# Gated attention with fp8-rounded operands inside a multi-stage transformer block

A Trainium2 kernel in raw Bass, and a series of changes to it. Each change is traced through the code, then its result is given.

The attention stage runs sixteen steps, eight head groups times two token halves, and `all_steps` unrolls the first two and last two and loops over the rest. In step `h` the tensor engine projects four 128-token tiles into the `PROJ` banks, while attention for unit `u = h - 1` uses `S_BANK`, `PT_BANK` and `CAT_BANK`, and output products run for unit `h - 2`. The scalar engine takes squares, keys, exponentials and transposed probabilities; gpsimd takes the powers and the probability scaling; the vector engine normalises, shifts, rounds to fp8 through `y16` and `e16`, and adds outputs into `acc`. The next group's weights pass through spare banks in pieces and are split into high and low parts. Every engine has its own queue, and only counted semaphores such as `normed`, `cat_taken`, `catq_ready` and `out_ready` order one engine against another.

## The inputs

The reference program's inputs, by name, type and shape:

~~~text
x: float32 [16, 64, 256]
ctx_2048: float32 [16, 64, 256]
g_xattn: float32 [2]
g_ffn: float32 [2]
L0_xattn_ln_w: float32 [256]
L0_xattn_ln_b: float32 [256]
L0_xattn_wq: float32 [2048, 256]
L0_xattn_wq_scale: float32 []
L0_xattn_q_in_scale: float32 [256]
L0_xattn_wqx: float32 [2048, 256]
L0_xattn_wqx_scale: float32 []
L0_xattn_qx_in_scale: float32 [256]
L0_xattn_wk: float32 [1024, 256]
L0_xattn_wk_scale: float32 []
L0_xattn_k_in_scale: float32 [256]
L0_xattn_wv: float32 [1024, 256]
L0_xattn_wv_scale: float32 []
L0_xattn_v_in_scale: float32 [256]
L0_xattn_w_kv_x: float32 [2048, 256]
L0_xattn_qln_w: float32 [128]
L0_xattn_qln_b: float32 [128]
L0_xattn_kln_w: float32 [128]
L0_xattn_kln_b: float32 [128]
L0_xattn_qxln_w: float32 [128]
L0_xattn_qxln_b: float32 [128]
L0_xattn_kxln_w: float32 [128]
L0_xattn_kxln_b: float32 [128]
L0_xattn_wproj: float32 [256, 4096]
L0_xattn_proj_w_scale: float32 []
L0_xattn_proj_in_scale: float32 []
L0_xattn_proj_smooth: float32 [4096]
L0_ffn_router_w: float32 [32, 256]
L0_ffn_w_gate: float32 [32, 256, 96]
L0_ffn_w_up: float32 [32, 256, 96]
L0_ffn_w_down: float32 [32, 96, 256]
L1_xattn_gamma: float32 []
L1_ffn_gate_W_packed: int32 [2048, 128]
L1_ffn_gate_scales: float32 [2048, 8]
L1_ffn_up_W_packed: int32 [2048, 128]
L1_ffn_up_scales: float32 [2048, 8]
L1_ffn_down_W_packed: int32 [256, 1024]
L1_ffn_down_scales: float32 [256, 64]
~~~

## The kernel

This version passes the check below. Parts that the changes do not touch are left out, as marked.

~~~python
from contextlib import ExitStack
import numpy as np
import concourse.bass as bass
from concourse import mybir
ALU = mybir.AluOpType
ACT = mybir.ActivationFunctionType
AX = mybir.AxisListType
F32 = mybir.dt.float32
F32R = mybir.dt.float32r
BF16 = mybir.dt.bfloat16
U16 = mybir.dt.uint16
FP8 = mybir.dt.float8e4
I32 = mybir.dt.int32
P = 128
BATCH, SEQ, HID = 16, 64, 256
TOKENS = BATCH * SEQ
TILES = TOKENS // P
CH = HID // P
HEADS, GROUPS, HD = 16, 8, 128
HPG = HEADS // GROUPS
EPS = 1e-5
FP8_MAX = 448.0
V_LNW, V_LNB, V_IN, V_HLN, V_SMOOTH, V_SCALAR = 0, 2, 4, 12, 20, 52
S_WQ, S_WQX, S_WK, S_WV, S_PW, S_PI, S_GX0, S_GX1, S_GF0, S_GF1, S_GAMMA = range(V_SCALAR, V_SCALAR + 11)
N_VEC = V_SCALAR + 11
EXPERTS, EXPERT_ROWS = 32, 96
STEPS = 8
class Core:
    pass
def row_stats(nc, dve, x, stats, mv, stats_out, s0, ready=None):
    for f in range(2):
        for n in range(4 * f, 4 * f + 4):
            if ready is not None:
                dve.wait_ge(*ready(n))
            nc.vector.bn_stats(stats[:, n, :], x[:, n, :]).then_inc(stats_out, 1)
        for n in range(4 * f, 4 * f + 4):
            dve.wait_ge(stats_out, s0 + 4 * f + n + 1)
            nc.vector.bn_aggr(mv[:, n, :], stats[:, n, :]).then_inc(stats_out, 1)
def row_rstd(nc, pool, mv, rstd, half_neg, stats_in, s0, chain, c0):
    for f in range(2):
        cols = slice(4 * f, 4 * f + 4)
        pool.wait_ge(stats_in, s0 + 8 * f + 8)
        nc.gpsimd.tensor_scalar(rstd[:, cols], mv[:, cols, 1], 1.0, EPS, ALU.mult, ALU.add).then_inc(chain, 1)
        pool.wait_ge(chain, c0 + 2 * f + 1)
        nc.gpsimd.tensor_tensor(rstd[:, cols], rstd[:, cols], half_neg[:, cols], ALU.pow).then_inc(chain, 1)
def row_scale(nc, dve, x, h, mv, rstd, rstd_in, d0, done):
    for n in range(TILES):
        if n % 4 == 0:
            dve.wait_ge(rstd_in, d0 + 2 * (n // 4) + 2)
        nc.vector.tensor_scalar(h[:, n, :], x[:, n, :], mv[:, n, 0:1], rstd[:, n:n + 1],
                                ALU.subtract, ALU.mult).then_inc(done, 1)
def round_to_fp8(nc, chain, y, e, out):
    chain(nc.vector.tensor_scalar(y, y, -FP8_MAX, FP8_MAX, ALU.max, ALU.min))
    chain(nc.vector.tensor_scalar(e.bitcast(U16), y.bitcast(U16), 0x7F80, None, ALU.bitwise_and))
    chain(nc.vector.tensor_scalar(e, e, 2.0 ** -6, 24.0, ALU.max, ALU.mult))
    chain(nc.vector.tensor_tensor(y, y, e, ALU.add))
    chain(nc.vector.tensor_tensor(out, y, e, ALU.subtract))
def gated_attention(nc, k, a):
    x, ident, centre, vec, ps = k.x, k.ident, k.centre, k.vec, k.ps
    with ExitStack() as st:
        sb = lambda name, shape, dt: st.enter_context(nc.sbuf_tensor(name, shape, dt))
        sem = lambda name: st.enter_context(nc.semaphore(name))
# ... lines 63 to 76 left out
        NB = 8
# ... lines 78 to 80 left out
        wt_lo = sb("wt_lo", [P, 2, CH, NB * P], F32R)
        wp_hi = sb("wp_hi", [P, 2 * HPG, HID], F32R)
        wp_lo = sb("wp_lo", [P, 2 * HPG, HID], F32R)
        qT = sb("qT", [P, 2, BATCH, HPG, SEQ], F32)
        kT = sb("kT", [P, 2, TOKENS], F32)
        v_rows = sb("v_rows", [P, TILES, 2 * HD], F32)
        qn = sb("qn", [P, 2, 6, HD], F32)
        square = sb("square", [P, 6, HD], BF16)
        sumsq = sb("sumsq", [P, 2, 6], F32)
        rstd = sb("rstd6", [P, 2, 6], F32)
        mx = sb("mx", [P, 2, 8], F32)
        total = sb("total", [P, 2, 8], F32)
        probs = sb("probs", [P, 2, 8, SEQ], F32)
        pT = sb("pT", [P, 4, 2, P], F32)
        y16, e16 = scaled16[:, :, 0:HPG], power16[:, 0:HPG]
        catq = sb("catq", [P, 2, HPG, 512], F32R)
        acc = sb("acc", [P, TILES, HID], F32)
        names = ("x_in0", "x_in1", "c_in", "v_in", "ident_in", "centre_in", "stats_done", "row_std_done", "row_normed", "c_turned", "c_high",
                 "c_low", "params_ready", "rows_turned", "affine_done", "scaled", "x_round", "quantised",
                 "w_in", "wp_in", "wt_ready", "wt_hi_done", "wt_lo_done", "wp_ready", "wp_hi_done", "wp_lo_done",
                 "proj_ready", "sq_done", "rstd_step", "rstd_ready", "normed", "v_copied", "tq_ready", "tk_ready",
                 "tq_copied", "tk_copied", "scores_ready", "max_done", "shifted", "exp_done", "total_done",
                 "rtotal_done", "probs_ready", "pt_ready", "pt_copied", "pv_ready", "cat_taken", "round_step", "catq_ready",
                 "out_ready", "out_added", "setup", "acc_zeroed", "fin_step")
        s = {n: sem("g_" + n) for n in names}
        block = st.enter_context(nc.Block())
        PROJ, S_BANK, PT_BANK, CAT_BANK = 0, 4, 5, 6
        ROW_BANKS = (0, 1, 6, 7)
        def later(n):
            return not isinstance(n, int) or n > 0
        def all_steps(eng, step):
            step(0, 0, 0, attend=False, output=False)
            step(0, 0, 1, output=False)
            with eng.Fori(1, GROUPS - 1, 2) as g:
                step(g, 1, 0)
                step(g, 1, 1)
                step(g + 1, 0, 0)
                step(g + 1, 0, 1)
            step(GROUPS - 1, 1, 0, more=False)
            step(GROUPS - 1, 1, 1, more=False)
        @block.sync
        def _(sp):
            def load_rows(g):
                if later(4 * g):
                    sp.wait_ge(s["wt_ready"], 4 * g)
                for j, name in enumerate(("wq", "wqx")):
                    src = a[name].rearrange("(g h d) i -> g d h i", h=HPG, d=HD)
                    sp.dma_start(w_rows[:, HPG * j:HPG * j + HPG, :], src[g]).then_inc(s["w_in"], 16)
                for j, (name, part) in enumerate((("wk", 0), ("w_kv_x", 0), ("w_kv_x", 1), ("wv", 0))):
                    src = a[name].rearrange("(r g d) i -> r g d i", g=GROUPS, d=HD)[part]
                    sp.dma_start(w_rows[:, 4 + j, :], src[g]).then_inc(s["w_in"], 16)
            def load_output_rows(g):
                if later(2 * g):
                    sp.wait_ge(s["wp_ready"], 2 * g)
                for att in range(2):
                    src = a["wproj"].rearrange("(c o) (t g f) -> t g o c f", o=P, t=2, g=GROUPS)[att]
                    sp.dma_start(wp_rows[:, :, att, :], src[g]).then_inc(s["wp_in"], 16)
            x_rows = a["x"].rearrange("b s d -> (b s) d").rearrange("(n p) d -> p n d", p=P)
            for f in range(2):
                sp.dma_start(x[:, 4 * f:4 * f + 4, :], x_rows[:, 4 * f:4 * f + 4, :]).then_inc(s[f"x_in{f}"], 16)
            sp.dma_start(ident[:], a["ident"]).then_inc(s["ident_in"], 16)
            sp.dma_start(c_rows[:], a["ctx"].rearrange("b s d -> (b s) d").rearrange("(n p) d -> p n d", p=P)).then_inc(s["c_in"], 16)
            load_rows(0)
            load_output_rows(0)
            load_rows(1)
            with sp.Fori(1, GROUPS - 1) as g:
                load_output_rows(g)
                load_rows(g + 1)
            load_output_rows(GROUPS - 1)
        @block.tensor
        def _(pe):
# ... lines 152 to 161 left out
            def turn_output_weights(g, att, bank):
# ... lines 163 to 168 left out
                last.then_inc(s["wp_ready"], 1)
            def project(h, half, i, par):
                first, tokens = PROJ + 2 * (i % 2), slice((4 * half + i) * P, (4 * half + i) * P + P)
                if later(4 * h + i - 1):
                    pe.wait_ge(s["tq_copied"], 4 * h + i - 1)
                    pe.wait_ge(s["tk_copied"], 4 * h + i - 1)
                for bank, col, n, kind, wcol in ((0, 0, 256, 0, 0), (0, 256, 256, 1, 256), (1, 0, 128, 2, 512),
                                                 (1, 128, 256, None, 640), (1, 384, 128, 3, 896)):
                    if kind is None:
                        terms = [(ctx_hi, wt_hi[:, par]), (ctx_hi, wt_lo[:, par]), (ctx_lo, wt_hi[:, par])]
                    else:
                        terms = [(xq[:, kind], wt_hi[:, par]), (xq[:, kind], wt_lo[:, par])]
                    steps = [(c, l, w) for c in range(CH) for l, w in terms]
                    for j, (c, left, w) in enumerate(steps):
                        last = mm(ps[:, first + bank, col:col + n], left[:, c, tokens], w[:, c, wcol:wcol + n],
                                  start=(j == 0), stop=(j == len(steps) - 1))
                last.then_inc(s["proj_ready"], 1)
            def turn_tile(h, i):
                pe.wait_ge(s["normed"], 4 * h + i + 1)
                for j in range(4):
                    last = nc.tensor.transpose(ps[:, PROJ + 2 * (i % 2), j * P:j * P + P], qn[:, i % 2, j, :], ident[:])
                last.then_inc(s["tq_ready"], 1)
                for j in range(2):
                    last = nc.tensor.transpose(ps[:, PROJ + 2 * (i % 2) + 1, j * P:j * P + P], qn[:, i % 2, 4 + j, :], ident[:])
                last.then_inc(s["tk_ready"], 1)
            def scores(u, half, r):
# ... lines 195 to 203 left out
                last.then_inc(s["scores_ready"], 1)
            def turn_probs(u, half, r):
                pe.wait_ge(s["probs_ready"], 2 * u + r + 1)
                for pair in range(4):
                    last = nc.tensor.transpose(ps[:, PT_BANK, pair * P:pair * P + P],
                                               probs[:, r, 2 * pair:2 * pair + 2, :].rearrange("p b t -> p (b t)"), ident[:])
                last.then_inc(s["pt_ready"], 1)
            def values(u, half, r):
                pe.wait_ge(s["pt_copied"], 4 * u + 2 * r + 2)
                if r == 0:
                    pe.wait_ge(s["v_copied"], 4 * u + 4)
                    if later(2 * u):
                        pe.wait_ge(s["out_added"], 2 * u)
                for j in range(2):
                    if r == 1:
                        pe.wait_ge(s["cat_taken"], 4 * u + j + 1)
                    for q in range(2):
                        pair = 2 * j + q
                        col = (1 - r) * HD
                        last = mm(ps[:, CAT_BANK + j, q * 256:q * 256 + 256], v_rows[:, 4 * half + pair, col:col + HD],
                                  pT[:, pair].rearrange("p b m -> p (b m)"), start=True, stop=True)
                    last.then_inc(s["pv_ready"], 1)
            def outputs(v, g):
                pe.wait_ge(s["catq_ready"], 2 * v + 2)
                pe.wait_ge(s["wp_lo_done"], 2 * g + 2)
                for j in range(2):
                    for q in range(2):
                        t = 2 * j + q
                        steps = [(f, w) for f in range(2 * HPG) for w in (wp_hi, wp_lo)]
                        for n, (f, w) in enumerate(steps):
                            last = mm(ps[:, CAT_BANK + j, q * HID:q * HID + HID],
                                      catq[:, f // HPG, f % HPG, t * P:t * P + P], w[:, f, :],
                                      start=(n == 0), stop=(n == len(steps) - 1))
                    last.then_inc(s["out_ready"], 1)
            def step(g, par, half, attend=True, output=True, more=True):
                h = 2 * g + half
# ... lines 240 to 253 left out
                if attend:
                    if half == 0:
                        pe.wait_ge(s["wp_lo_done"], 2 * g)
                    elif more:
                        pe.wait_ge(s["wt_lo_done"], new + 3)
                    scores(u, uh, 0)
                project(h, half, 1, par)
                turn_tile(h, 0)
                if attend:
                    scores(u, uh, 1)
                if pieces[0]:
                    if attend and later(4 * u):
                        pe.wait_ge(s["pt_copied"], 4 * u)
                    pieces[0][0](PT_BANK)
                project(h, half, 2, par)
                turn_tile(h, 1)
                if output:
                    outputs(h - 2, g - 1)
                if attend:
                    if pieces[0]:
                        pe.wait_ge(s[pieces[0][1]], pieces[0][2])
                    turn_probs(u, uh, 0)
                if pieces[1]:
                    if attend:
                        pe.wait_ge(s["shifted"], 2 * u + 2)
                    pieces[1][0](S_BANK)
                project(h, half, 3, par)
                if attend:
                    values(u, uh, 0)
                    turn_probs(u, uh, 1)
                turn_tile(h, 2)
                if pieces[2]:
                    pe.wait_ge(s[pieces[1][1]], pieces[1][2])
                    pieces[2][0](S_BANK)
                if attend:
                    values(u, uh, 1)
                turn_tile(h, 3)
            pe.wait_ge(s["ident_in"], 16)
            pe.wait_ge(s["c_in"], 16)
            for j in range(2 * CH):
                half, c = divmod(j, CH)
                for t in range(4):
                    last = nc.tensor.transpose(ps[:, j, t * P:t * P + P], c_rows[:, half * 4 + t, c * P:c * P + P], ident[:])
                last.then_inc(s["c_turned"], 1)
            pe.wait_ge(s["centre_in"], 16)
            for j in range(4):
                turn_weights(0, j, 4 + j)
            for j in range(2 * CH):
                half, c = divmod(j, CH)
                pe.wait_ge(s["row_normed"], TILES + 4 * half + 4)
                if half == 0:
                    pe.wait_ge(s["c_low"], j + 1)
# ... lines 306 to 311 left out
            pe.wait_ge(s["c_low"], 2 * CH)
            pe.wait_ge(s["setup"], 1)
            all_steps(pe, step)
            u = 2 * GROUPS - 1
# ... lines 316 to 325 left out
        SCALED = (((0, 256, 0), (256, 256, 2)), ((0, 128, 4), (128, 256, None), (384, 128, 6)))
        @block.scalar
        def _(act):
# ... lines 329 to 339 left out
            def output_weights_high(g, j, bank):
                act.wait_ge(s["wp_ready"], 2 * g + j + 1)
                nc.scalar.copy(wp_hi[:, HPG * j:HPG * j + HPG, :].rearrange("p h o -> p (h o)"),
                               ps[:, bank, :]).then_inc(s["wp_hi_done"], 1)
            def squares(h, half, i):
                n = 4 * h + i
                act.wait_ge(s["proj_ready"], n + 1)
                if later(n - 1):
                    act.wait_ge(s["rstd_ready"], n - 1)
                if later(n):
                    act.wait_ge(s["sq_done"], n)
                for j in range(6):
                    bank = PROJ + 2 * (i % 2) + j // 4
                    last = nc.scalar.activation(square[:, j, :], ps[:, bank, (j % 4) * P:(j % 4) * P + P], ACT.Square,
                                                scale=float(HD) ** -0.5, accum_out=sumsq[:, i % 2, j:j + 1])
                last.then_inc(s["sq_done"], 1)
                nc.scalar.copy(v_rows[:, 4 * half + i, :], ps[:, PROJ + 2 * (i % 2) + 1, 256:512]).then_inc(s["v_copied"], 1)
            def keys(h, half, i):
                t = 4 * half + i
                act.wait_ge(s["tk_ready"], 4 * h + i + 1)
                for r in range(2):
                    last = nc.scalar.activation(kT[:, r, t * P:t * P + P], ps[:, PROJ + 2 * (i % 2) + 1, r * P:r * P + P],
                                                ACT.Identity, bias=vec[:, V_HLN + 5 + 2 * r:V_HLN + 6 + 2 * r],
                                                scale=vec[:, V_HLN + 4 + 2 * r:V_HLN + 5 + 2 * r])
                last.then_inc(s["tk_copied"], 1)
            def exponent(u, r):
                act.wait_ge(s["shifted"], 2 * u + r + 1)
                nc.scalar.activation(probs[:, r], probs[:, r], ACT.Exp, scale=float(HD) ** -0.5).then_inc(s["exp_done"], 1)
            def probs_out(u, r):
                act.wait_ge(s["pt_ready"], 2 * u + r + 1)
                if not (isinstance(u, int) and u == 0 and r == 0):
                    act.wait_ge(s["pv_ready"], 4 * u + 2 * r)
                for b in range(2):
                    rows = slice(64 * b, 64 * b + 64)
                    nc.scalar.copy(pT[rows, :, b, :], ps[rows, PT_BANK, :].rearrange("p (q m) -> p q m", q=4)
                                   ).then_inc(s["pt_copied"], 1)
            def step(g, par, half, attend=True, output=True, more=True):
                h = 2 * g + half
                u = h - 1
                def piece(n, bank):
                    if half == 0 or n == 0:
                        if more:
                            weights_high(g + 1, 1 - par, 3 * half + n, bank)
                    else:
                        output_weights_high(g, n - 1, bank)
                squares(h, half, 0)
                if attend:
                    exponent(u, 0)
                squares(h, half, 1)
                keys(h, half, 0)
                if attend:
                    exponent(u, 1)
                piece(0, PT_BANK)
                squares(h, half, 2)
                keys(h, half, 1)
                if attend:
                    probs_out(u, 0)
                piece(1, S_BANK)
                squares(h, half, 3)
                if attend:
                    probs_out(u, 1)
                keys(h, half, 2)
                piece(2, S_BANK)
                keys(h, half, 3)
            act.dma_start(vec[:], a["vec"]).then_inc(s["v_in"], 16)
            act.dma_start(centre[:], a["centre"]).then_inc(s["centre_in"], 16)
            act.wait_ge(s["v_in"], 16)
            nc.scalar.activation(k.gain[:, :], vec[:, S_GX0:S_GF1 + 1], ACT.Tanh)
            for j in range(2 * CH):
                half, c = divmod(j, CH)
                act.wait_ge(s["c_turned"], j + 1)
                nc.scalar.copy(ctx_hi[:, c, half * 512:half * 512 + 512], ps[:, j, :]).then_inc(s["c_high"], 1)
            act.wait_ge(s["params_ready"], 6)
            for j in range(4):
# ... lines 414 to 432 left out
            probs_out(u, 1)
        @block.gpsimd
        def _(pool):
            nc.gpsimd.memset(k.eps[:], EPS)
            nc.gpsimd.memset(k.half_neg[:], -0.5).then_inc(s["row_std_done"], 1)
            pool.wait_ge(s["row_std_done"], 1)
            row_rstd(nc, pool, mv, row_std, k.half_neg, s["stats_done"], 0, s["row_std_done"], 1)
            row_rstd(nc, pool, mv, row_std, k.half_neg, s["stats_done"], 2 * TILES, s["row_std_done"], 5)
            nc.gpsimd.memset(acc[:], 0.0).then_inc(s["acc_zeroed"], 1)
            nc.gpsimd.memset(pT[:], 0.0).then_inc(s["setup"], 1)
            def rstd_of(h, i):
                n = 4 * h + i
                pool.wait_ge(s["sq_done"], n + 1)
                if later(n - 1):
                    pool.wait_ge(s["normed"], n - 1)
                nc.gpsimd.tensor_tensor(rstd[:, i % 2, :], sumsq[:, i % 2, :], k.eps[:, 0:6], ALU.add
                                        ).then_inc(s["rstd_step"], 1)
                pool.wait_ge(s["rstd_step"], n + 1)
                nc.gpsimd.tensor_tensor(rstd[:, i % 2, :], rstd[:, i % 2, :], k.half_neg[:, 0:6], ALU.pow
                                        ).then_inc(s["rstd_ready"], 1)
            def normalise_probs(u, r):
                pool.wait_ge(s["rtotal_done"], 2 * u + r + 1)
                nc.gpsimd.tensor_tensor(probs[:, r], probs[:, r], total[:, r, :].unsqueeze(2).broadcast_to([P, 8, SEQ]),
                                        ALU.mult).then_inc(s["probs_ready"], 1)
            def step(g, par, half, attend=True, output=True, more=True):
                h = 2 * g + half
                rstd_of(h, 0)
# ... lines 460 to 471 left out
        def _(dve):
            def quantise_rows(j):
                half, c = divmod(j, CH)
                n = [0]
                def chain(ins):
                    n[0] += 1
                    if n[0] == 5:
                        ins.then_inc(s["quantised"], 1)
                    else:
                        ins.then_inc(s["x_round"], 1)
                        dve.wait_ge(s["x_round"], 4 * j + n[0])
                dve.wait_ge(s["scaled"], 4 * j + 4)
                if j > 0:
                    dve.wait_ge(s["quantised"], j)
                round_to_fp8(nc, chain, scaled16[:, j % 2], power16[:], xq[:, :, c, half * 512:half * 512 + 512])
            def weights_low(g, par, j, bank):
                c, half = divmod(j, 2)
                dve.wait_ge(s["wt_hi_done"], 4 * g + j + 1)
                for col, n, scale in SCALED[half]:
                    cols = slice(half * 512 + col, half * 512 + col + n)
                    dst, high, src = wt_lo[:, par, c, cols], wt_hi[:, par, c, cols].bitcast(F32), ps[:, bank, col:col + n]
                    if scale is None:
                        last = nc.vector.tensor_tensor(dst, src, high, ALU.subtract)
                    else:
                        last = nc.vector.scalar_tensor_tensor(dst, src, w_scale[:, scale + c:scale + c + 1], high,
                                                              ALU.mult, ALU.subtract)
                last.then_inc(s["wt_lo_done"], 1)
            def output_weights_low(g, j, bank):
                dve.wait_ge(s["wp_hi_done"], 2 * g + j + 1)
                nc.vector.tensor_tensor(wp_lo[:, HPG * j:HPG * j + HPG, :].rearrange("p h o -> p (h o)"), ps[:, bank, :],
                                        wp_hi[:, HPG * j:HPG * j + HPG, :].rearrange("p h o -> p (h o)").bitcast(F32),
                                        ALU.subtract).then_inc(s["wp_lo_done"], 1)
            def normalise(h, i):
                n = 4 * h + i
                dve.wait_ge(s["rstd_ready"], n + 1)
                if later(n - 1):
                    dve.wait_ge(s["tk_ready"], n - 1)
                bank = PROJ + 2 * (i % 2)
                nc.vector.tensor_tensor(qn[:, i % 2, 0:4, :], ps[:, bank, :].rearrange("p (h d) -> p h d", h=4),
                                        rstd[:, i % 2, 0:4].unsqueeze(2).broadcast_to([P, 4, HD]), ALU.mult)
                dve.wait_ge(s["v_copied"], n + 1)
                nc.vector.tensor_tensor(qn[:, i % 2, 4:6, :], ps[:, bank + 1, 0:256].rearrange("p (h d) -> p h d", h=2),
                                        rstd[:, i % 2, 4:6].unsqueeze(2).broadcast_to([P, 2, HD]), ALU.mult
                                        ).then_inc(s["normed"], 1)
            def queries(h, half, i):
                t = 4 * half + i
                dve.wait_ge(s["tq_ready"], 4 * h + i + 1)
                for r in range(2):
                    last = nc.vector.tensor_scalar(qT[:, r, 2 * t:2 * t + 2].rearrange("p b h s -> p h b s"),
                                                   ps[:, PROJ + 2 * (i % 2), 256 * r:256 * r + 256].rearrange("p (h b s) -> p h b s", h=HPG, b=2),
                                                   vec[:, V_HLN + 2 * r:V_HLN + 2 * r + 1],
                                                   vec[:, V_HLN + 2 * r + 1:V_HLN + 2 * r + 2], ALU.mult, ALU.add)
                last.then_inc(s["tq_copied"], 1)
            def shift(u, r):
                dve.wait_ge(s["scores_ready"], 2 * u + r + 1)
                scores = ps[:, S_BANK, :].rearrange("p (b t) -> p b t", b=8)
                nc.vector.tensor_reduce(mx[:, r, :], scores, AX.X, ALU.max).then_inc(s["max_done"], 1)
                dve.wait_ge(s["max_done"], 2 * u + r + 1)
                if not (isinstance(u, int) and u == 0):
                    dve.wait_ge(s["pt_ready"], 2 * u + r - 1)
                nc.vector.tensor_tensor(probs[:, r], scores, mx[:, r, :].unsqueeze(2).broadcast_to([P, 8, SEQ]),
                                        ALU.subtract).then_inc(s["shifted"], 1)
            def totals(u, r):
                dve.wait_ge(s["exp_done"], 2 * u + r + 1)
                nc.vector.tensor_reduce(total[:, r, :], probs[:, r], AX.X, ALU.add).then_inc(s["total_done"], 1)
                dve.wait_ge(s["total_done"], 2 * u + r + 1)
                nc.vector.reciprocal(total[:, r, :], total[:, r, :]).then_inc(s["rtotal_done"], 1)
            def take(u, g, r):
                if later(2 * u + r - 1):
                    dve.wait_ge(s["catq_ready"], 2 * u + r - 1)
                for j in range(2):
                    dve.wait_ge(s["pv_ready"], 4 * u + 2 * r + j + 1)
                    dst = y16[:, r, :, j * 256:j * 256 + 256].rearrange("p h (b s) -> p b h s", b=4)
                    src = ps[:, CAT_BANK + j, :].rearrange("p (b h s) -> p b h s", b=4, h=HPG)
                    for h in range(HPG):
                        factor = r_smooth[:, r, bass.ds(2 * g + h, 1)] if not isinstance(g, int) else r_smooth[:, r, 2 * g + h:2 * g + h + 1]
                        last = nc.vector.tensor_scalar(dst[:, :, h, :], src[:, :, h, :], factor, None, ALU.mult)
                    last.then_inc(s["cat_taken"], 1)
            def quantise(u, r):
                dve.wait_ge(s["cat_taken"], 4 * u + 2 * r + 2)
                if later(2 * u):
                    dve.wait_ge(s["out_ready"], 2 * u)
                steps = [0]
                def chain(ins):
                    steps[0] += 1
                    if steps[0] == 5:
                        ins.then_inc(s["catq_ready"], 1)
                    else:
                        ins.then_inc(s["round_step"], 1)
                        dve.wait_ge(s["round_step"], 4 * (2 * u + r) + steps[0])
                round_to_fp8(nc, chain, y16[:, r], e16, catq[:, r])
            def add_outputs(v, half):
                for j in range(2):
                    dve.wait_ge(s["out_ready"], 2 * v + j + 1)
                    rows = acc[:, 4 * half + 2 * j:4 * half + 2 * j + 2, :].rearrange("p t o -> p (t o)")
                    nc.vector.tensor_tensor(rows, rows, ps[:, CAT_BANK + j, :], ALU.add).then_inc(s["out_added"], 1)
            def step(g, par, half, attend=True, output=True, more=True):
                h = 2 * g + half
                u, ug = h - 1, (g if half else g - 1)
                def piece(n, bank):
                    if half == 0 or n == 0:
                        if more:
                            weights_low(g + 1, 1 - par, 3 * half + n, bank)
                    else:
                        output_weights_low(g, n - 1, bank)
                if output:
                    quantise(u - 1, 0)
                if attend:
                    shift(u, 0)
                normalise(h, 0)
                if attend:
                    totals(u, 0)
                queries(h, half, 0)
                if output:
                    quantise(u - 1, 1)
                if attend:
                    shift(u, 1)
                normalise(h, 1)
                if attend:
                    totals(u, 1)
                piece(0, PT_BANK)
                queries(h, half, 1)
                if not attend:
                    quantise_rows(3)
                if output:
                    add_outputs(u - 1, half)
                normalise(h, 2)
                piece(1, S_BANK)
                if attend:
                    take(u, ug, 0)
                queries(h, half, 2)
                normalise(h, 3)
                piece(2, S_BANK)
                if attend:
                    take(u, ug, 1)
                queries(h, half, 3)
            row_stats(nc, dve, x, stats, mv, s["stats_done"], 0, ready=lambda n: (s[f"x_in{n // 4}"], 16))
            dve.wait_ge(s["v_in"], 16)
            nc.vector.reciprocal(r_in[:], vec[:, V_IN:V_IN + 8]).then_inc(s["params_ready"], 1)
            nc.vector.reciprocal(r_smooth[:], vec[:, V_SMOOTH:V_SMOOTH + 2 * HEADS].rearrange("p (a h) -> p a h", a=2)
                                 ).then_inc(s["params_ready"], 1)
            for t in range(4):
                nc.vector.tensor_scalar(w_scale[:, CH * t:CH * t + CH], vec[:, V_IN + CH * t:V_IN + CH * t + CH],
                                        vec[:, S_WQ + t:S_WQ + t + 1], None, ALU.mult).then_inc(s["params_ready"], 1)
            row_scale(nc, dve, x, h_rows, mv, row_std, s["row_std_done"], 1, s["row_normed"])
            row_stats(nc, dve, h_rows, stats, mv, s["stats_done"], 2 * TILES, ready=lambda n: (s["row_normed"], n + 1))
            for j in range(2 * CH):
                half, c = divmod(j, CH)
                cols = slice(half * 512, half * 512 + 512)
                dve.wait_ge(s["c_high"], j + 1)
                nc.vector.tensor_tensor(ctx_lo[:, c, cols], ps[:, j, :], ctx_hi[:, c, cols].bitcast(F32), ALU.subtract
                                        ).then_inc(s["c_low"], 1)
            row_scale(nc, dve, h_rows, h_rows, mv, row_std, s["row_std_done"], 5, s["row_normed"])
            dve.wait_ge(s["params_ready"], 6)
            for j in range(4):
                weights_low(0, 0, j, 4 + j)
            quantise_rows(0)
            quantise_rows(1)
            quantise_rows(2)
            dve.wait_ge(s["acc_zeroed"], 1)
            all_steps(dve, step)
            u = 2 * GROUPS - 1
            quantise(u - 1, 0)
            shift(u, 0)
            totals(u, 0)
            quantise(u - 1, 1)
            shift(u, 1)
            totals(u, 1)
            add_outputs(u - 1, 0)
            take(u, GROUPS - 1, 0)
            take(u, GROUPS - 1, 1)
            quantise(u, 0)
            quantise(u, 1)
            add_outputs(u, 1)
            nc.vector.tensor_scalar(mx[:, 0, 0:1], vec[:, S_PW:S_PW + 1], vec[:, S_PI:S_PI + 1], k.gain[:, 0:1],
                                    ALU.mult, ALU.mult).then_inc(s["fin_step"], 1)
            dve.wait_ge(s["fin_step"], 1)
            dve.wait_ge(s["out_added"], 4 * GROUPS)
            nc.vector.scalar_tensor_tensor(x[:].rearrange("p t o -> p (t o)"), acc[:].rearrange("p t o -> p (t o)"),
                                           mx[:, 0, 0:1], x[:].rearrange("p t o -> p (t o)"), ALU.mult, ALU.add)
def turn_normalised(nc, k, name, interleaved):
    x, ident, ps = k.x, k.ident, k.ps
    with ExitStack() as st:
        sb = lambda n, shape, dt: st.enter_context(nc.sbuf_tensor(name + n, shape, dt))
        sem = lambda n: st.enter_context(nc.semaphore(name + n))
        h = sb("h", [P, TILES, HID], F32)
        stats = sb("stats", [P, TILES, 6], F32)
        mv = sb("mv", [P, TILES, 2], F32)
        rstd = sb("rstd", [P, TILES], F32)
        stats_done, rstd_step, normed, turned, high = [sem(n) for n in ("stats_done", "rstd_step", "normed", "turned", "high")]
        block = st.enter_context(nc.Block())
        @block.gpsimd
        def _(pool):
            row_rstd(nc, pool, mv, rstd, k.half_neg, stats_done, 0, rstd_step, 0)
# ... lines 666 to 690 left out
def route(nc, k, a):
    E, K = EXPERTS, 8
    ps, ident = k.ps, k.ident
    with ExitStack() as st:
        sb = lambda n, shape, dt: st.enter_context(nc.sbuf_tensor("route_" + n, shape, dt))
        sem = lambda n: st.enter_context(nc.semaphore("route_" + n))
# ... lines 697 to 710 left out
        @block.sync
        def _(sp):
            sp.dma_start(r_rows[:], a["router"]).then_inc(r_in, 16)
        @block.tensor
        def _(pe):
# ... lines 716 to 736 left out
            def chain(ins):
                n_step[0] += 1
                ins.then_inc(step, 1)
                dve.wait_ge(step, n_step[0])
# ... lines 741 to 770 left out
def gated_mlp(nc, k, a, name, moe, gain):
    NBLK = 3 if moe else 2
    STEPS = 8
    WG, WD = NBLK * P, NBLK * HID
    WALL = 2 * CH * WG + WD
    ps, x, ident = k.ps, k.x, k.ident
    func = ACT.Silu if moe else ACT.Gelu_apprx_tanh
    G_BANK, U_BANK, R_BANK, OUT = 0, 1, 2, 4
    with ExitStack() as st:
        sb = lambda n, shape, dt: st.enter_context(nc.sbuf_tensor(name + n, shape, dt))
        sem = lambda n: st.enter_context(nc.semaphore(name + n))
# ... lines 782 to 802 left out
        N_IN = 2
        used = "gated" if moe else "inner_done"
        def arrived(eng, j, b):
            eng.wait_ge(s[f"w_in{b}"], 16 * N_IN * (j + 1))
        @block.sync
        def _(sp):
            def load(j, b, free):
                if free:
                    if moe:
                        sp.wait_ge(s["d_done"], 2 * NBLK * (2 * j + b - 1))
                        sp.wait_ge(s["w_lo_done"], 2 * j + b - 1)
                    else:
                        sp.wait_ge(s["w_ready"], 2 * j + b - 1)
                if moe:
                    sp.dma_start(w_all[:, b, :], a["experts"][2 * j + b]).then_inc(s[f"w_in{b}"], 16)
                    sp.dma_start(pick[:, b, :], a["pick"][2 * j + b]).then_inc(s[f"w_in{b}"], 16)
                else:
                    sp.dma_start(codes[:, b], a["codes"][2 * j + b]).then_inc(s[f"w_in{b}"], 16)
                    sp.dma_start(w_scales[:, b], a["code_scales"][2 * j + b]).then_inc(s[f"w_in{b}"], 16)
            load(0, 0, False)
            load(0, 1, False)
# ... lines 824 to 827 left out
        def _(pool):
            nc.gpsimd.memset(zero[:], 0.0).then_inc(s["zeroed"], 1)
            def low(j, b, free):
                pool.wait_ge(s["w_hi_done"], 2 * j + b + 1)
                nc.gpsimd.tensor_tensor(w_lo[:, b, :], w_all[:, b, :], w_hi[:, b, :].bitcast(F32), ALU.subtract
                                        ).then_inc(s["w_lo_done"], 1)
# ... lines 834 to 1000 left out
def mixture_of_experts(nc, k, a):
    with ExitStack() as st:
        sb = lambda n, shape, dt: st.enter_context(nc.sbuf_tensor("moe_" + n, shape, dt))
# ... lines 1004 to 1009 left out
def nvfp4_mlp(nc, k, a):
    with ExitStack() as st:
        sb = lambda n, shape, dt: st.enter_context(nc.sbuf_tensor("ffn_" + n, shape, dt))
# ... lines 1013 to 1016 left out
C_HEADS, C_DIM, C_PARTS = 8, 8, 4
C_ROWS = C_DIM * C_PARTS
C_GROUP = P // C_ROWS
def channel_attention(nc, k, a):
    x, ident, vec, ps = k.x, k.ident, k.vec, k.ps
    with ExitStack() as st:
        sb = lambda n, shape, dt: st.enter_context(nc.sbuf_tensor("ca_" + n, shape, dt))
        sem = lambda n: st.enter_context(nc.semaphore("ca_" + n))
# ... lines 1025 to 1034 left out
        with ExitStack() as st1:
            sb1 = lambda n, shape, dt: st1.enter_context(nc.sbuf_tensor("ca_" + n, shape, dt))
            sem1 = lambda n: st1.enter_context(nc.semaphore("ca_" + n))
# ... lines 1038 to 1046 left out
            @block.sync
            def _(sp):
                sp.dma_start(c_rows[:], a["ctx"].rearrange("b s d -> (b s) d").rearrange("(n p) d -> p n d", p=P)).then_inc(s1["c_in"], 16)
                sp.dma_start(spread_in[:], a["spread"]).then_inc(s1["m_in"], 16)
                sp.dma_start(minus_in[:], a["minus"]).then_inc(s1["m_in"], 16)
            @block.gpsimd
            def _(pool):
                nc.gpsimd.memset(vmask[:], 0.0).then_inc(s1["zeroed"], 1)
                nc.gpsimd.memset(mx[:], 0.0)
                pool.wait_ge(s1["zeroed"], 1)
# ... lines 1057 to 1062 left out
            def _(pe):
                pe.wait_ge(s1["c_in"], 16)
                for j in range(2 * CH):
                    c, half = divmod(j, 2)
# ... lines 1067 to 1070 left out
            def _(act):
                act.wait_ge(s1["c_in"], 16)
                nc.scalar.copy(c_hi[:], c_rows[:]).then_inc(s1["c_high"], 1)
                for j in range(2 * CH):
                    act.wait_ge(s1["turned"], j + 1)
# ... lines 1076 to 1082 left out
            def _(dve):
                row_stats(nc, dve, x, stats, mv, s1["stats_done"], 0)
                row_scale(nc, dve, x, h, mv, rstd, s1["rstd_step"], 0, s1["normed"])
                nc.vector.tensor_scalar(gain[:], vec[:, S_GAMMA:S_GAMMA + 1], k.gain[:, 1:2], None, ALU.mult)
                dve.wait_ge(s1["c_high"], 1)
                nc.vector.tensor_tensor(c_lo[:], c_rows[:], c_hi[:].bitcast(F32), ALU.subtract)
                dve.wait_ge(s1["h_high"], 1)
# ... lines 1090 to 1097 left out
        A_BANK, B_BANK, REP_BANK, MT_BANK = 0, 2, 5, 6
        OUT_BANK = (4, 7)
        block = st.enter_context(nc.Block())
        LAST = BATCH // 2 - 1
        def cut(head):
            group, j = divmod(head, C_GROUP)
            return group, slice(C_ROWS * j, C_ROWS * j + C_ROWS)
# ... lines 1105 to 1190 left out
            def take_rows(i, par, group):
                act.wait_ge(s["rep_ready"], 2 * (2 * i + par) + group + 1)
                nc.scalar.copy(qk_rows[:, par, group].rearrange("p w n -> p (w n)"), ps[:, REP_BANK, :]).then_inc(s["rep_copied"], 1)
# ... lines 1194 to 1216 left out
        def _(pool):
            def values(i, par, first=False):
                if not first:
                    pool.wait_ge(s["pv_done"], C_HEADS * (2 * i + par - 1))
                flat = vmask[:, par].rearrange("p c h m -> p c (h m)")
                for head in range(C_HEADS):
                    col = head * P + par * 64 + head * C_DIM
                    src = cT[:].rearrange("p c (n b m) -> p c n b m", b=2, m=64)[:, :, i, par, head * C_DIM:head * C_DIM + C_DIM]
                    last = nc.gpsimd.tensor_copy(flat[:, :, col:col + C_DIM], src)
                last.then_inc(s["values_set"], 1)
# ... lines 1227 to 1242 left out
            def take_maxima(i, par):
                dve.wait_ge(s["mt_ready"], 2 * i + par + 1)
                nc.vector.tensor_copy(mT[:], ps[:, MT_BANK, 0:HID]).then_inc(s["mt_copied"], 1)
# ... lines 1246 to 1277 left out
def build(nc, a, out, stages):
    k = Core()
    with ExitStack() as ctx:
        sb = lambda name, shape, dt: ctx.enter_context(nc.sbuf_tensor(name, shape, dt))
# ... lines 1282 to 1288 left out
        k.ps = ctx.enter_context(nc.psum_tensor("ps", [P, 8, 512], F32))
        for stage in stages:
            stage(nc, k, a)
        stored = ctx.enter_context(nc.semaphore("stored"))
        with nc.Block() as block:
            @block.sync
            def _(sp):
                sp.dma_start(out.rearrange("b s d -> (b s) d").rearrange("(n p) d -> p n d", p=P), k.x[:]).then_inc(stored, 16)
                sp.wait_ge(stored, 16)
def pack_vectors(v):
    col = lambda n: np.ascontiguousarray(np.asarray(v[n]).reshape(-1, P).T)
# ... lines 1300 to 1309 left out
def lay_out(inputs):
# ... lines 1311 to 1336 left out
    pick = np.tile(rows[None, :] == np.arange(EXPERTS)[:, None], (3, 1)).astype(mybir.dt.np(BF16))
# ... lines 1338 to 1346 left out
def kernel(**inputs):
# ... lines 1348 to 1351 left out
    a = {n: nc.dram_tensor("in_" + n, x.shape, mybir.dt.from_np(x.dtype), kind="ExternalInput").ap() for n, x in arrays.items()}
    out = nc.dram_tensor("out_0", (BATCH, SEQ, HID), F32, kind="ExternalOutput").ap()
# ... lines 1354 to 1357 left out
~~~

## The check

Each version is built for the chip and then run in the instruction-level simulator with its race detector on. The run must end, and the outputs must be finite and agree with the reference within bounds. A version can fail by a data race (a PSUM bank conflict among them), a semaphore race, a deadlock, NaN or inf, wrong values, a read of memory that it has not written, or a refusal by the build. The simulator fills memory that was never written with NaN and refuses most reads of bytes that still belong to an earlier tile.

## Change 1, to the kernel above

~~~diff
--- before.py
+++ after.py
@@ -615,6 +615,7 @@
                                         vec[:, S_WQ + t:S_WQ + t + 1], None, ALU.mult).then_inc(s["params_ready"], 1)
             row_scale(nc, dve, x, h_rows, mv, row_std, s["row_std_done"], 1, s["row_normed"])
             row_stats(nc, dve, h_rows, stats, mv, s["stats_done"], 2 * TILES, ready=lambda n: (s["row_normed"], n + 1))
+            nc.vector.memset(acc[:], 0.0).then_inc(s["fin_step"], 1)
             for j in range(2 * CH):
                 half, c = divmod(j, CH)
                 cols = slice(half * 512, half * 512 + 512)
@@ -627,11 +628,8 @@
                 weights_low(0, 0, j, 4 + j)
             quantise_rows(0)
             quantise_rows(1)
-            quantise_rows(2)
-            dve.wait_ge(s["acc_zeroed"], 1)
             all_steps(dve, step)
             u = 2 * GROUPS - 1
-            quantise(u - 1, 0)
             shift(u, 0)
             totals(u, 0)
             quantise(u - 1, 1)
~~~

The change adds a vector-engine memset of `acc` that increments `fin_step`, and removes `quantise_rows(2)`, the `acc_zeroed` wait and the tail's `quantise(u - 1, 0)`. Two things are to be checked: whether the gpsimd and vector memsets of `acc` and the later `add_outputs` are ordered against each other, and whether `quantised` and `catq_ready` still reach every count that is waited for.

Each `row_stats` call adds 16 to `stats_done`, eight from `bn_stats` and eight from `bn_aggr`, so the second call reaches 32 with its last `bn_aggr`. The new `nc.vector.memset(acc[:], 0.0)` stands behind that instruction and signals only `fin_step`. Gpsimd's last wait on the vector engine before `nc.gpsimd.memset(acc[:], 0.0)` is `pool.wait_ge(stats_in, s0 + 8 * f + 8)`, here 16 + 8 + 8 = 32. It covers the last `bn_aggr` and nothing behind it. Gpsimd does not wait on `fin_step` before writing, and no vector wait on gpsimd's memset stands ahead of the vector memset (the removed `acc_zeroed` wait stood behind that place), so two engines write all of `acc` unordered. This is a data race.

`quantised` stands at 2 after `quantise_rows(0)` and `quantise_rows(1)`, yet `quantise_rows(3)` in the first step waits for 3, the count the removed call gave. In the tail, `catq_ready` also misses the count of `quantise(u - 1, 0)`. Both are second faults that stop the vector engine, but later: gpsimd's memset needs only `stats_done` 32 from the prologue, so it runs even beside a stopped vector engine.

Verdict: it fails with a data race.

Result: the version failed with a data race.

~~~text
RaceCondition: Single-core race (core 0)
WRITE(acc) without proper synchronization with prior op WRITE(acc) which is DVE instruction #47, but this WRITE is only synchronized with DVE instructions through #46.
Prior Instruction I-3222 : DVE Memset out=[dt.float32@acc_set:[[2048, 128], [1, 2048]]] mode=Const constant=0  update:S[g_fin_step]++1
Current Instruction I-2854 :  PL Memset out=[dt.float32@acc_set:[[2048, 128], [1, 2048]]] mode=Const constant=0  update:S[g_acc_zeroed]++1
~~~

## Change 2, to the kernel above

This one passes the check and is taken as given; later changes start from it.

~~~diff
--- before.py
+++ after.py
@@ -92,7 +92,7 @@
         total = sb("total", [P, 2, 8], F32)
         probs = sb("probs", [P, 2, 8, SEQ], F32)
         pT = sb("pT", [P, 4, 2, P], F32)
-        y16, e16 = scaled16[:, :, 0:HPG], power16[:, 0:HPG]
+        y16, e16 = scaled16[:, 0, 0:HPG], power16[:, 0:HPG]
         catq = sb("catq", [P, 2, HPG, 512], F32R)
         acc = sb("acc", [P, TILES, HID], F32)
         names = ("x_in0", "x_in1", "c_in", "v_in", "ident_in", "centre_in", "stats_done", "row_std_done", "row_normed", "c_turned", "c_high",
@@ -265,25 +265,27 @@
                     if attend and later(4 * u):
                         pe.wait_ge(s["pt_copied"], 4 * u)
                     pieces[0][0](PT_BANK)
-                project(h, half, 2, par)
-                turn_tile(h, 1)
                 if output:
                     outputs(h - 2, g - 1)
-                if attend:
-                    if pieces[0]:
-                        pe.wait_ge(s[pieces[0][1]], pieces[0][2])
+                turn_tile(h, 1)
+                if pieces[0]:
+                    pe.wait_ge(s[pieces[0][1]], pieces[0][2])
+                if attend:
                     turn_probs(u, uh, 0)
+                project(h, half, 2, par)
+                if attend:
+                    values(u, uh, 0)
                 if pieces[1]:
+                    pieces[1][0](PT_BANK)
+                project(h, half, 3, par)
+                turn_tile(h, 2)
+                if attend:
+                    if pieces[1]:
+                        pe.wait_ge(s[pieces[1][1]], pieces[1][2])
+                    turn_probs(u, uh, 1)
+                if pieces[2]:
                     if attend:
                         pe.wait_ge(s["shifted"], 2 * u + 2)
-                    pieces[1][0](S_BANK)
-                project(h, half, 3, par)
-                if attend:
-                    values(u, uh, 0)
-                    turn_probs(u, uh, 1)
-                turn_tile(h, 2)
-                if pieces[2]:
-                    pe.wait_ge(s[pieces[1][1]], pieces[1][2])
                     pieces[2][0](S_BANK)
                 if attend:
                     values(u, uh, 1)
@@ -390,15 +392,15 @@
                 if attend:
                     exponent(u, 1)
                 piece(0, PT_BANK)
+                keys(h, half, 1)
+                if attend:
+                    probs_out(u, 0)
                 squares(h, half, 2)
-                keys(h, half, 1)
-                if attend:
-                    probs_out(u, 0)
-                piece(1, S_BANK)
+                piece(1, PT_BANK)
                 squares(h, half, 3)
+                keys(h, half, 2)
                 if attend:
                     probs_out(u, 1)
-                keys(h, half, 2)
                 piece(2, S_BANK)
                 keys(h, half, 3)
             act.dma_start(vec[:], a["vec"]).then_inc(s["v_in"], 16)
@@ -537,11 +539,11 @@
                 dve.wait_ge(s["total_done"], 2 * u + r + 1)
                 nc.vector.reciprocal(total[:, r, :], total[:, r, :]).then_inc(s["rtotal_done"], 1)
             def take(u, g, r):
-                if later(2 * u + r - 1):
-                    dve.wait_ge(s["catq_ready"], 2 * u + r - 1)
+                if later(2 * u + r):
+                    dve.wait_ge(s["catq_ready"], 2 * u + r)
                 for j in range(2):
                     dve.wait_ge(s["pv_ready"], 4 * u + 2 * r + j + 1)
-                    dst = y16[:, r, :, j * 256:j * 256 + 256].rearrange("p h (b s) -> p b h s", b=4)
+                    dst = y16[:, :, j * 256:j * 256 + 256].rearrange("p h (b s) -> p b h s", b=4)
                     src = ps[:, CAT_BANK + j, :].rearrange("p (b h s) -> p b h s", b=4, h=HPG)
                     for h in range(HPG):
                         factor = r_smooth[:, r, bass.ds(2 * g + h, 1)] if not isinstance(g, int) else r_smooth[:, r, 2 * g + h:2 * g + h + 1]
@@ -559,7 +561,7 @@
                     else:
                         ins.then_inc(s["round_step"], 1)
                         dve.wait_ge(s["round_step"], 4 * (2 * u + r) + steps[0])
-                round_to_fp8(nc, chain, y16[:, r], e16, catq[:, r])
+                round_to_fp8(nc, chain, y16, e16, catq[:, r])
             def add_outputs(v, half):
                 for j in range(2):
                     dve.wait_ge(s["out_ready"], 2 * v + j + 1)
@@ -574,8 +576,6 @@
                             weights_low(g + 1, 1 - par, 3 * half + n, bank)
                     else:
                         output_weights_low(g, n - 1, bank)
-                if output:
-                    quantise(u - 1, 0)
                 if attend:
                     shift(u, 0)
                 normalise(h, 0)
@@ -590,15 +590,17 @@
                 if attend:
                     totals(u, 1)
                 piece(0, PT_BANK)
+                if output:
+                    add_outputs(u - 1, half)
                 queries(h, half, 1)
+                if attend:
+                    take(u, ug, 0)
+                piece(1, PT_BANK)
                 if not attend:
                     quantise_rows(3)
-                if output:
-                    add_outputs(u - 1, half)
                 normalise(h, 2)
-                piece(1, S_BANK)
-                if attend:
-                    take(u, ug, 0)
+                if attend:
+                    quantise(u, 0)
                 queries(h, half, 2)
                 normalise(h, 3)
                 piece(2, S_BANK)
@@ -628,10 +630,8 @@
             quantise_rows(0)
             quantise_rows(1)
             quantise_rows(2)
-            dve.wait_ge(s["acc_zeroed"], 1)
             all_steps(dve, step)
             u = 2 * GROUPS - 1
-            quantise(u - 1, 0)
             shift(u, 0)
             totals(u, 0)
             quantise(u - 1, 1)
@@ -639,8 +639,8 @@
             totals(u, 1)
             add_outputs(u - 1, 0)
             take(u, GROUPS - 1, 0)
+            quantise(u, 0)
             take(u, GROUPS - 1, 1)
-            quantise(u, 0)
             quantise(u, 1)
             add_outputs(u, 1)
             nc.vector.tensor_scalar(mx[:, 0, 0:1], vec[:, S_PW:S_PW + 1], vec[:, S_PI:S_PI + 1], k.gain[:, 0:1],
~~~

## Change 3, on top of change 2

~~~diff
--- before.py
+++ after.py
@@ -576,6 +576,8 @@
                             weights_low(g + 1, 1 - par, 3 * half + n, bank)
                     else:
                         output_weights_low(g, n - 1, bank)
+                if output:
+                    quantise(u - 1, 0)
                 if attend:
                     shift(u, 0)
                 normalise(h, 0)
@@ -630,6 +632,7 @@
             quantise_rows(0)
             quantise_rows(1)
             quantise_rows(2)
+            dve.wait_ge(s["acc_zeroed"], 1)
             all_steps(dve, step)
             u = 2 * GROUPS - 1
             shift(u, 0)
~~~

The change adds `quantise(u - 1, 0)` at the start of each vector step that has output, keeping the later `quantise(u, 0)`, and restores the `acc_zeroed` wait. Two things are to be checked: whether `y16` holds the rows that each `quantise` call is meant to round, and whether `catq_ready` and `round_step` advance exactly as the waits in `take`, `outputs` and `chain` assume.

Step h = 1 has u = 0 and runs `take(u, ug, 0)`, `quantise(u, 0)` and `take(u, ug, 1)` on the single `y16`. Step h = 2 is the first with `output`, and it now opens with `quantise(u - 1, 0)`, unit 0 and r = 0 a second time. Its waits are `cat_taken` 2 and `out_ready` 0. The r = 0 `take` already gave `cat_taken` 2; the r = 1 `take` gives 3 and 4. The first clamp in `round_to_fp8` therefore reads `scaled16` with no wait on the r = 1 `take` that last wrote it: a data race. The rows are also the wrong ones, since the call stores r = 1 rows in `catq[:, 0]` and leaves y + e in `y16` for the later `quantise(u - 1, 1)`.

The counters go wrong next. The first call left `round_step` at 4, so the repeated call's waits for 1 to 4 hold nothing, and it moves the count to 8, which voids the waits 5 to 8 of `quantise(u - 1, 1)`. It raises `catq_ready` to 2, the count for which `outputs` waits, before `catq[:, 1]` is written. All of this lies behind the repeated call's first read.

Verdict: it fails with a data race.

Result: the version failed with a data race.

~~~text
RaceCondition: Single-core race (core 0)
READ(scaled16) without proper synchronization with prior op WRITE(scaled16) which is DVE instruction #148, but this READ is only synchronized with DVE instructions through #146.
Prior Instruction I-3410 : DVE TensorScalarPtr wait:S[g_pv_ready]>=3 out=[dt.bfloat16@scaled16_set:[[4096, 128], [1, 256]]] in=[dt.float32@ps_set+3072:[[4096, 128], [128, 4], [1, 64]], dt.float32@r_smooth_set+16:[[32, 128], [1, 1]]] op0=AluOpType.mult reverse0=False op1=AluOpType.bypass reverse1=False apply_transpose=False is_tensor_scalar_addr=False is_scalar_tensor_tensor=False is_tensor_tensor_scan=False negate_second_output=False 
[cut]
~~~

## Change 4, on top of change 2

~~~diff
--- before.py
+++ after.py
@@ -101,7 +101,7 @@
                  "proj_ready", "sq_done", "rstd_step", "rstd_ready", "normed", "v_copied", "tq_ready", "tk_ready",
                  "tq_copied", "tk_copied", "scores_ready", "max_done", "shifted", "exp_done", "total_done",
                  "rtotal_done", "probs_ready", "pt_ready", "pt_copied", "pv_ready", "cat_taken", "round_step", "catq_ready",
-                 "out_ready", "out_added", "setup", "acc_zeroed", "fin_step")
+                 "out_ready", "out_added", "setup", "fin_step")
         s = {n: sem("g_" + n) for n in names}
         block = st.enter_context(nc.Block())
         PROJ, S_BANK, PT_BANK, CAT_BANK = 0, 4, 5, 6
@@ -440,7 +440,6 @@
             pool.wait_ge(s["row_std_done"], 1)
             row_rstd(nc, pool, mv, row_std, k.half_neg, s["stats_done"], 0, s["row_std_done"], 1)
             row_rstd(nc, pool, mv, row_std, k.half_neg, s["stats_done"], 2 * TILES, s["row_std_done"], 5)
-            nc.gpsimd.memset(acc[:], 0.0).then_inc(s["acc_zeroed"], 1)
             nc.gpsimd.memset(pT[:], 0.0).then_inc(s["setup"], 1)
             def rstd_of(h, i):
                 n = 4 * h + i
@@ -597,10 +596,12 @@
                     take(u, ug, 0)
                 piece(1, PT_BANK)
                 if not attend:
+                    quantise_rows(2)
+                normalise(h, 2)
+                if attend:
+                    quantise(u, 0)
+                else:
                     quantise_rows(3)
-                normalise(h, 2)
-                if attend:
-                    quantise(u, 0)
                 queries(h, half, 2)
                 normalise(h, 3)
                 piece(2, S_BANK)
@@ -617,6 +618,7 @@
                                         vec[:, S_WQ + t:S_WQ + t + 1], None, ALU.mult).then_inc(s["params_ready"], 1)
             row_scale(nc, dve, x, h_rows, mv, row_std, s["row_std_done"], 1, s["row_normed"])
             row_stats(nc, dve, h_rows, stats, mv, s["stats_done"], 2 * TILES, ready=lambda n: (s["row_normed"], n + 1))
+            nc.vector.memset(acc[:], 0.0).then_inc(s["fin_step"], 1)
             for j in range(2 * CH):
                 half, c = divmod(j, CH)
                 cols = slice(half * 512, half * 512 + 512)
@@ -629,7 +631,6 @@
                 weights_low(0, 0, j, 4 + j)
             quantise_rows(0)
             quantise_rows(1)
-            quantise_rows(2)
             all_steps(dve, step)
             u = 2 * GROUPS - 1
             shift(u, 0)
@@ -645,7 +646,7 @@
             add_outputs(u, 1)
             nc.vector.tensor_scalar(mx[:, 0, 0:1], vec[:, S_PW:S_PW + 1], vec[:, S_PI:S_PI + 1], k.gain[:, 0:1],
                                     ALU.mult, ALU.mult).then_inc(s["fin_step"], 1)
-            dve.wait_ge(s["fin_step"], 1)
+            dve.wait_ge(s["fin_step"], 2)
             dve.wait_ge(s["out_added"], 4 * GROUPS)
             nc.vector.scalar_tensor_tensor(x[:].rearrange("p t o -> p (t o)"), acc[:].rearrange("p t o -> p (t o)"),
                                            mx[:, 0, 0:1], x[:].rearrange("p t o -> p (t o)"), ALU.mult, ALU.add)
~~~

The change moves the zeroing of `acc` from gpsimd to a vector memset counted on `fin_step`, raises the final wait to 2, and moves `quantise_rows(2)` into the first step and `quantise_rows(3)` within it. Two things are to be checked: whether `acc` is zeroed before the first `add_outputs` reads it, and whether both calls fill `xq` before `project` reads its second half, without a circular wait.

Only the vector engine writes `acc` now: gpsimd's memset is gone, together with the name `acc_zeroed`, and no line waits for that name. The new memset stands before the subtractions that signal `c_low`. The Trainium skill states that the vector queue is strict FIFO, so `c_low` at 4 lies behind the memset. The tensor engine takes `pe.wait_ge(s["c_low"], 2 * CH)` before `all_steps`, and `add_outputs` waits for `out_ready` from matmuls issued after that. The memset makes `fin_step` 1 and the write of `mx[:, 0, 0:1]` makes it 2, so the final wait for 2 covers both.

In the first step, half 0 projects tokens 0 to 511, filled by `quantise_rows(0)` and `quantise_rows(1)`, which stay before `all_steps`. The moved calls fill tokens 512 to 1023, so the vector lines ahead of them need nothing they produce. They keep the order 2, 3, so the waits for `quantised` 2 and 3 and the `x_round` counts are met. Both precede `normalise(h, 3)`, and `turn_tile(h, 3)` waits for its `normed` 4 before the tensor engine enters half 1.

Verdict: it passes the check.

Result: the version passed the check.

## Change 5, on top of change 2

~~~diff
--- before.py
+++ after.py
@@ -590,17 +590,15 @@
                 if attend:
                     totals(u, 1)
                 piece(0, PT_BANK)
+                queries(h, half, 1)
+                if not attend:
+                    quantise_rows(3)
                 if output:
                     add_outputs(u - 1, half)
-                queries(h, half, 1)
+                normalise(h, 2)
+                piece(1, S_BANK)
                 if attend:
                     take(u, ug, 0)
-                piece(1, PT_BANK)
-                if not attend:
-                    quantise_rows(3)
-                normalise(h, 2)
-                if attend:
-                    quantise(u, 0)
                 queries(h, half, 2)
                 normalise(h, 3)
                 piece(2, S_BANK)
@@ -630,6 +628,7 @@
             quantise_rows(0)
             quantise_rows(1)
             quantise_rows(2)
+            dve.wait_ge(s["acc_zeroed"], 1)
             all_steps(dve, step)
             u = 2 * GROUPS - 1
             shift(u, 0)
~~~

The change reorders the middle of the vector step, gives `piece(1, ...)` the bank `S_BANK`, removes `quantise(u, 0)` from the step, and restores the `acc_zeroed` wait. Two things are to be checked: whether `piece(1, S_BANK)` reads the bank into which the tensor engine turned those weights, and whether `catq_ready` reaches the count for which `take(u, ug, 1)` waits.

The tensor engine still runs `pieces[1][0](PT_BANK)` and the scalar engine `piece(1, PT_BANK)`, while the vector engine now runs `piece(1, S_BANK)`. In the first step its `weights_low` therefore reads bank 4, which holds no piece 1; the weights are in bank 5. The order matters too. `normalise(h, 2)` gives `normed` 3, and the three reads of `piece(1, S_BANK)` come behind it. On the tensor engine `turn_tile(h, 2)` waits for that `normed` 3. Next comes the wait on piece 1's semaphore, but it sits under `if attend:`, as does the wait for `shifted`, and this step has no attention. So `pieces[2][0](S_BANK)` begins matmuls into bank 4 while the vector engine's reads of bank 4 are unordered against it. The Trainium skill's PSUM page makes that a bank collision on the chip: a data race.

`catq_ready` has a second fault. With `quantise(u, 0)` removed, `take(u, ug, 1)` with u = 0 waits for 1 and no earlier vector line gives it, so the queue would stop. That is step h = 1, one step after the conflict in bank 4.

Verdict: it fails with a data race.

Result: the version failed with a data race.

~~~text
PsumBankConflict: PSUM bank conflict (core 0): PE WRITE(ps) and the earlier DVE READ(ps) both use PSUM bank 4, partitions 0-31, and nothing orders them: the earlier instruction is DVE instruction #103 and engine PE is only synchronized with DVE instructions through #100. Two engines may not access one 2048-byte PSUM bank within the same 32-partition quadrant at the same time, reads included and whether or not their bytes overlap (here partitions 0-127 on DVE and 0-127 on PE): the bank is one single-ported RAM per partition and the hardware does not arbitrate. On trn2 the NEFF runs to completion and NRT reports TRAINIUM_NC_ERROR_TYPE_PSUM_COLLISION (NRT_EXEC_COMPLETED_WITH_ERR, code 1004), a colliding read can return corrupted data and a colliding Activation or DVE write is mostly dropped; measured for every pairing of a PE write, an Activation read or write and a DVE read or write in one block, clean across quadrants and across banks. Order the two with a semaphore wait, or put them on different banks. (neuron-cc's scheduler fences such pairs, in a pass concourse does not run; Tile serializes the accesses to each PSUM bank.)
[cut]
~~~
